# A change to a kernel

A Trainium2 kernel in raw Bass. Each change is traced through the code before it is run; then its result is given, and at the end why.

## The inputs

From the reference program:

~~~python
kernel_name = 'mk_lm_tower_d2_tok_ids512_r4_a0b03f'
~~~

The reference program's inputs, by name, type and shape:

~~~text
x: int32 [4, 512]
itok_BS_0_4999: int32 [4, 512]
fside_BS_numeric_value: float32 [4, 512]
mask_BS_i1_0: int32 [4, 512]
L0_tok_event_table: float32 [5000, 128]
L0_tok_value_table: float32 [1250, 128]
L0_tok_w1: float32 [1, 64]
L0_tok_b1: float32 [64]
L0_tok_w2: float32 [64, 128]
L0_tok_b2: float32 [128]
L0_attn_Wq: float32 [128, 128]
L0_attn_bq: float32 [128]
L0_attn_Wk: float32 [128, 128]
L0_attn_bk: float32 [128]
L0_attn_Wv: float32 [128, 128]
L0_attn_bv: float32 [128]
L0_attn_Wo: float32 [128, 128]
L0_attn_bo: float32 [128]
L0_ffn_Wq: float32 [128, 1024]
L0_ffn_bq: float32 [1024]
L0_ffn_keys: float32 [8, 2, 64, 64]
L0_ffn_w_down: float32 [4096, 128]
L0_ffn_w_up: float32 [4096, 128]
L1_attn_w_q: float32 [128, 512]
L1_attn_w_k: float32 [128, 512]
L1_attn_w_v: float32 [128, 512]
L1_attn_w_out: float32 [512, 128]
L1_attn_b_out: float32 [128]
L1_ffn_gate_weight: float32 [128, 16]
L1_ffn_w1: float32 [16, 128, 128]
L1_ffn_b1: float32 [16, 128]
L1_ffn_w2: float32 [16, 128, 128]
L1_ffn_b2: float32 [16, 128]
~~~

## The kernel

This version passes the check below. Parts that the changes do not touch are left out, as marked.

~~~python
import concourse.bass as bass
from concourse import mybir
from contextlib import ExitStack
def tower(nc, x_idx, val_idx, num_rows, mask_idx, event_table, value_table, tok_w1, tok_b1, tok_w2b2,
          a0_wqkv, a0_bqkv, a0_wo, a0_bo, pk_wqT, pk_bq, pk_keys, pk_down, pk_up,
          a1_wq, a1_wk, a1_wv, a1_wo, a1_bo, moe_gate, moe_w1, moe_b1, moe_w2, moe_b2, out):
    F32, F16, F32R = mybir.dt.float32, mybir.dt.float16, mybir.dt.float32r
    I32, U32, U16 = mybir.dt.int32, mybir.dt.uint32, mybir.dt.uint16
    ALU, ACT, AX = mybir.AluOpType, mybir.ActivationFunctionType, mybir.AxisListType
    ds = bass.ds
    P = 128
    B, S, D = 4, 512, 128
    TPB = S // P
    NT = B * TPB
    EPS = 1e-5
    HD = tok_w1.shape[0]
    H = 8
    UNITS = H * TPB
    DH0 = D // H
    AUG = 32
    HPG = P // AUG
    DH1 = 64
    NK, TOP = 64, 8
    HK = H * TOP
    NU, NV = 128, 32
    HALF = P // 2
    GT = 16
    GP = HALF // GT
    T2 = HALF // 2
    P_UNIT = 1024.0
    NG = NV // 4
    IG = 4
    NE, CAP = 16, S // 16 * 2
    EP = 32
    EMB = (0, 4, 5, 6)
    VD, VP = GP - 1, GP + 1
    LOGITS = (0, 1, 6)
    KEY_BANKS = (1, 2, 3, 0)
    FIRST_QKV = (4, 5, 6, 7)
    DRAIN_QKV = (7, 6, 0, 1)
    EARLY_GATHERS = 13
    KT_EARLY = 4
    GATED = 10
    with ExitStack() as ctx:
        def sb(name, shape, dt=F32):
            return ctx.enter_context(nc.sbuf_tensor(name, shape, dt))
        def sem(name):
            return ctx.enter_context(nc.semaphore(name))
        bank = [ctx.enter_context(nc.psum_tensor(f"bank{i}", [P, 512], F32))[:, :] for i in range(2)]
        quad = ctx.enter_context(nc.psum_tensor("quad", [P, 4, 512], F32))
        bank += [quad[:, i, :] for i in range(4)]
        bank += [ctx.enter_context(nc.psum_tensor(f"bank{i}", [P, 512], F32))[:, :] for i in (6, 7)]
        uvpT16 = bank[7].bitcast(F16)[:, 256:256 + 4 * P].rearrange("p (n t) -> p n t", n=4)
        h = sb("h", [P, NT * D])
        ident = sb("ident", [P, P])
        ones = sb("ones", [P, P])
        table_out = sb("table_out", [1, 2])
        mhalf = sb("mhalf", [P, TPB])
        def h_tile(t):
            return h[:, ds(t * D, D)]
        stats = sb("stats", [P, TPB, 6])
        mv = sb("mv", [P, TPB, 2])
        veps = sb("veps", [P, TPB])
# ... lines 64 to 83 left out
        class Scope:
            def __init__(self):
                self.stack = ExitStack()
            def sb(self, name, shape, dt=F32):
                return self.stack.enter_context(nc.sbuf_tensor(name, shape, dt))
            def close(self):
                self.stack.close()
# ... lines 91 to 101 left out
                    self.rspread = sc.sb(n + "_rspread", [P, TPB, HPG, AUG])
                    self.rT = sc.sb(n + "_rT", [P, S])
                else:
                    self.en = sc.sb(n + "_en", [P, 3, S])
                    self.rowsum = sc.sb(n + "_rowsum", [P, 4])
                    self.rrec = sc.sb(n + "_rrec", [P, 4])
        num_b, tanhT = wd_t[0:HD, 0:B * S], wd_t[0:HD + 1, B * S:2 * B * S]
        ev_rows, vv_rows = wu_t[:, 0:NT * D], wu_t[:, NT * D:2 * NT * D]
        idx_e = sb("idx_e", [P, NT], I32)
        idx_v = sb("idx_v", [P, NT], I32)
        mask_i = sb("mask_i", [P, NT], I32)
        mask_f = sb("mask_f", [P, NT])
        w1c = sb("w1c", [HD, 1])
        b1c = sb("b1c", [HD, 1])
        sB = Scope()
        mB = AttentionMemory("a0", sB, 1, True)
        oT0 = sB.sb("oT0", [P, H // HPG, S])
        qkv0 = sB.sb("qkv0", [P, TPB, 3 * D])
        q_aug = sB.sb("q_aug", [P, TPB * H, AUG])
        k_aug = sB.sb("k_aug", [P, TPB * H, AUG])
        q_st = sB.sb("q_st", [P, TPB * H, 4, AUG])
        k_st = sB.sb("k_st", [P, TPB * H, 2, 2, AUG])
        HALF_UNITS = UNITS // 2
        R_BANK = (7, 2)
        st0 = sB.sb("st0", [P, 12, TPB, H])
        dev, dev2, k2, q2 = [q_st[:, :, n, 0:DH0].rearrange("p (h j) d -> p j h d", j=TPB) for n in range(4)]
        q4 = qkv0[:, :, 0:D].rearrange("p j (h d) -> p j h d", h=H)
        k4 = qkv0[:, :, D:2 * D].rearrange("p j (h d) -> p j h d", h=H)
        key_load = q_st[:].rearrange("p n q a -> p (n q a)")
        wqT_s, keys_s, bqb_s = [key_load[:, n * 1024:(n + 1) * 1024].rearrange("p (h d) -> p h d", h=H) for n in range(3)]
        qa = q_aug[:].rearrange("p (h j) a -> p j h a", j=TPB)
        ka = k_aug[:].rearrange("p (h j) a -> p j h a", j=TPB)
        both = [P, TPB * H // 2, 2, AUG]
        sB.close()
        sC = Scope()
        relu_in_t = sC.sb("relu_in", [P, 2, NV, P])
        vals_t = sC.sb("vals", [P, NV * P])
        vals = vals_t[:].rearrange("p (v t) -> p v t", v=NV)
        one_u = sC.sb("one_u", [P, T2, NU, 2], F16)
        one_v = sC.sb("one_v", [P, T2, NV, 2], F16)
        w_v = sC.sb("w_v", [P, T2, 2, 2, NV, 2], F16)
        g_sb = sC.sb("g_sb", [P, 3, GT * NV])
        sC.sb("attention_tail", [P, 1664])
        iota_u = sC.sb("iota_u", [P, NU, 2], F16)
        iota_v = sC.sb("iota_v", [P, NV, 2], F16)
        middle = sC.sb("middle", [P, 1])
        iota8 = sC.sb("iota8", [P, TOP, HK], F16)
# ... lines 149 to 166 left out
        def half(q):
            return slice(q * UNITS // 2, (q + 1) * UNITS // 2)
        def weigh_args(t, c, k, weights):
            tok = slice(c * GT + k * GT // 2, c * GT + (k + 1) * GT // 2)
            return (vals.rearrange("p v (q t) -> p v q t", q=2)[:, :, :, tok],
                    relu_in_t[:, t % 2].rearrange("p v (q t) -> p v q t", q=2)[:, :, :, tok],
                    weights.rearrange("p (t q v) -> p v q t", q=2, v=NV), ALU.mult)
        def xnT_tile(t):
            return xnT[:, (t % TPB) * P:(t % TPB + 1) * P]
# ... lines 176 to 180 left out
        QP = H // 2
# ... lines 182 to 208 left out
        emb_masked = sem("emb_masked")
        r_spread, rT_ps, rT_sb = sem("sums_spread"), sem("sumsT_in_psum"), sem("sumsT_in_sbuf")
        out_dma = sem("out_dma")
        class LN:
            def __init__(self, n):
                self.var = sem(n + "_var_ready")
                self.rstd = sem(n + "_rstd_ready")
                self.xn = sem(n + "_xn_ready")
                self.ps = sem(n + "_xnT_in_psum")
                self.sb = sem(n + "_xnT_in_sbuf")
        lnB, lnC, lnD, lnE = LN("lnB"), LN("lnC"), LN("lnD"), LN("lnE")
        class ATT:
            def __init__(self, n, mem, oT, group, scale):
# ... lines 222 to 228 left out
                self.tr = sem(n + "_expT_in_psum")
                self.hi = sem(n + "_expT_hi")
                self.lo = sem(n + "_expT_lo")
                self.pv = sem(n + "_pv_done")
                self.ots = sem(n + "_outT_in_sbuf")
                self.proj = sem(n + "_projected")
                self.add = sem(n + "_h_added")
        a0, a1 = ATT("a0", mB, oT0, HPG, 1.0), ATT("a1", mD, oT1, 1, DH1 ** -0.5)
        qkv_ps, qkv_sb = sem("qkv_in_psum"), sem("qkv_in_sbuf")
        squares, dev_rdy, k_aug_rdy = sem("squares"), sem("q_centred"), sem("k_aug_ready")
# ... lines 239 to 297 left out
        def _(pool):
            nc.gpsimd.memset(ident[:], 0.0)
            nc.gpsimd.memset(ones[:], 1.0)
            nc.gpsimd.memset(mhalf[:], -0.5)
            nc.gpsimd.memset(ones_r[:].bitcast(F32), 1.0)
            pool.drain()
            nc.gpsimd.affine_select(out=ident[:], in_=ident[:], compare_op=ALU.not_equal, fill=1.0, base=0,
                                    pattern=[[-1, P]], channel_multiplier=1).then_inc(consts, 1)
            def gather(first, stop):
                for n in range(first, stop):
                    t, (rows, idx, table) = n // 2, ((ev_rows, idx_e, event_table), (vv_rows, idx_v, value_table))[n % 2]
                    nc.gpsimd.indirect_dma_start(
                        out=rows[:, t * D:(t + 1) * D], out_offset=None, in_=table,
                        in_offset=bass.IndirectOffsetOnAxis(ap=idx[:, t:t + 1].bitcast(U32), axis=0)).then_inc(gath[t // TPB], 16)
            pool.wait_ge(ld_idx, 32)
            gather(0, EARLY_GATHERS)
            def rstd_step(ln, i, n):
                pool.wait_ge(ln.var, i + 1)
                nc.gpsimd.tensor_tensor(rstd[:, 0:n], veps[:, 0:n], mhalf[:, 0:n], ALU.pow).then_inc(ln.rstd, 1)
            def spread_sums(b, g):
                pool.wait_ge(a0.rc, 2 * b + g + 1)
                if not (isinstance(b, int) and b == 0 and g == 0):
                    pool.wait_ge(rT_ps, 2 * b + g)
                for_rows = [P, HPG, TPB, AUG]
                nc.gpsimd.tensor_tensor(mB.rspread[:].rearrange("p j a n -> p a j n"),
                                        mB.rrec[:, g * HALF_UNITS:(g + 1) * HALF_UNITS].rearrange("p (a j) -> p a j", j=TPB)
                                        .unsqueeze(3).to_broadcast(for_rows),
                                        ones[:, 0:AUG].unsqueeze(1).unsqueeze(1).to_broadcast(for_rows),
                                        ALU.mult).then_inc(r_spread, 1)
            def normalise(a, b):
                m = a.mem
                for s in range(UNITS):
                    pool.wait_ge(a.rc, b * UNITS + s + 1)
                    if s >= 3:
                        pool.wait_ge(a.tr, b * UNITS + s - 2)
                    nc.gpsimd.tensor_tensor(m.en[:, s % 3, :], m.e[:, s % 3, :],
                                            m.rrec[:, s % 4:s % 4 + 1].to_broadcast([P, S]),
                                            ALU.mult).then_inc(a.nr, 1)
# ... lines 336 to 346 left out
            nc.gpsimd.iota(iota8[:], [[1, TOP], [0, HK]], base=0, channel_multiplier=0,
                           allow_small_or_imprecise_dtypes=True)
            nc.gpsimd.tensor_copy(ident16[:], ident[:])
            nc.gpsimd.memset(middle[:], 0.5 - NV)
            pool.drain()
            nc.gpsimd.tensor_scalar(iota_v[:], iota_u[:, 0:NV], 0.5, None, ALU.add)
            nc.gpsimd.memset(psp[:], 0.0).then_inc(consts, 1)
            def weigh_second(t):
                for n, (c, k, slot) in enumerate(((0, 0, 2), (0, 1, 0), (1, 1, 1), (2, 1, 0), (3, 1, 1))):
                    pool.wait_ge(g_cp, t * VP + n + 1)
                    if n == 0:
                        pool.wait_ge(relu_rdy, (t + 1) * NG)
                        pool.wait_ge(onehot, (t + 1) * GP)
                    nc.gpsimd.tensor_tensor(*weigh_args(t, c, k, g_sb[:, slot, :])).then_inc(vals_pool, 1)
            def split_p(t):
                both = [P, 2, HK]
                pool.wait_ge(z_rdy, t + 1)
                nc.gpsimd.tensor_tensor(p32[:].rearrange("p (h k) -> p h k", h=H), pe_[:],
                                        pz[:, 2].unsqueeze(2).to_broadcast([P, H, TOP]), ALU.mult).then_inc(p_done, 1)
                pool.drain()
                if t:
                    pool.wait_ge(uvpT_ps, t)
                nc.gpsimd.tensor_copy(uvp[:, 2], p32[:].unsqueeze(1).to_broadcast(both))
                pool.drain()
                nc.gpsimd.tensor_tensor(uvp[:, 3], p32[:].unsqueeze(1).to_broadcast(both), uvp[:, 2],
                                        ALU.subtract).then_inc(p_split, 1)
            def normalise_xn(i):
                if i:
                    pool.wait_ge(lnC.ps, i * TPB)
                pool.drain()
                for j in range(TPB):
                    last = nc.gpsimd.tensor_scalar(xn[:, j, :], h_tile(i * TPB + j), mv[:, j, 0:1], rstd[:, j:j + 1],
                                                   ALU.subtract, ALU.mult)
                last.then_inc(lnC.xn, 1)
# ... lines 381 to 397 left out
        def _(act):
            def copy_xnT(ln, i, n=S, src=None, dst=None):
                act.wait_ge(ln.ps, i + 1)
                nc.scalar.copy(xnT[:, 0:n] if dst is None else dst,
                               bank[7][:, 0:n]).then_inc(ln.sb, 1)
            def copy_rT(b, g):
                act.wait_ge(rT_ps, 2 * b + g + 1)
                nc.scalar.copy(mB.rT[:], bank[R_BANK[g]][:, :]).then_inc(rT_sb, 1)
            def attention(a, b, next_ln=None, n=None, dst=None, tail=None, early_ln=None):
                m = a.mem
                def exp(s):
                    act.wait_ge(a.mx, b * UNITS + s + 1)
                    if s >= 3:
                        act.wait_ge(a.tr if a is a0 else a.nr, b * UNITS + s - 2)
                    sum_at = s if a is a0 else s % 4
                    nc.scalar.activation(m.e[:, s % 3, :], bank[LOGITS[s % 3]][:, :], ACT.Exp,
                                         bias=m.negmax[:, s % 4:s % 4 + 1],
                                         accum_out=m.rowsum[:, sum_at:sum_at + 1]).then_inc(a.ex, 1)
                def expT_hi(s):
                    hd, j = s // TPB, s % TPB
                    act.wait_ge(a.tr, b * UNITS + s + 1)
                    if j == 0 and hd >= 2:
                        act.wait_ge(a.pv, b * UNITS + TPB * (hd - 1))
                    nc.scalar.copy(m.eT[:, hd % 2, 0, :, j * P:(j + 1) * P],
                                   bank[2 + s % 2].rearrange("p (c n) -> p c n", c=TPB)).then_inc(a.hi, 1)
                def outT(g):
                    act.wait_ge(a.pv, b * UNITS + TPB * a.group * (g + 1))
                    nc.scalar.copy(a.oT[:, g, :], bank[4 + g % 2]).then_inc(a.ots, 1)
                for s in range(UNITS + 9):
                    if s < UNITS:
                        exp(s)
                    if 0 <= s - 3 < UNITS:
                        expT_hi(s - 3)
                    done = s - 8
                    if a is not a0 and done > 0 and done % (TPB * a.group) == 0:
                        outT(done // (TPB * a.group) - 1)
                    if a is a0 and s == HALF_UNITS + 5:
                        copy_rT(b, 0)
                    if s == UNITS + 4 and next_ln is not None:
                        copy_xnT(next_ln, b + 1 if n is None else n, dst=dst)
                    if s == UNITS - 2 and early_ln is not None:
                        copy_xnT(early_ln, b + 1)
                    if tail is not None:
                        tail(s)
            act.wait_ge(ld_tok, 80)
            for b in range(B):
                nc.scalar.activation(tanhT[0:HD, b * S:(b + 1) * S], num_b[:, b * S:(b + 1) * S], ACT.Tanh,
                                     bias=b1c[:, 0:1], scale=w1c[:, 0:1]).then_inc(tanh_done, 1)
            def copy_kT(b, n):
                act.wait_ge(augT_ps, b * 2 * H + n + 1)
                nc.scalar.copy(mB.kT[:, 0, n, :], bank[n % 4][:, :]).then_inc(augT_act, 1)
            def heads0(b, before=None):
                act.wait_ge(qkv_sb, b * TPB + TPB)
                nc.scalar.square(k2, k4).then_inc(squares, 1)
                nc.scalar.copy(ka[:, :, :, 0:DH0], k4)
                nc.scalar.activation(table_out[:, 0:1], ones[0:1, 0:1], ACT.Sqrt)
                if before is not None:
                    copy_rT(before, 1)
                act.wait_ge(dev_rdy, b + 1)
                nc.scalar.square(dev2, dev).then_inc(squares, 1)
                nc.scalar.square(q2, q4).then_inc(squares, 1)
                act.drain()
                act.wait_ge(k_aug_rdy, b + 1)
                nc.scalar.copy(k_st[:, half(0), :, 0, :].bitcast(F32R), k_aug[:, half(0)].unsqueeze(2).to_broadcast(both)).then_inc(st_hi, 1)
                act.wait_ge(sig2, b + 1)
# ... lines 463 to 482 left out
            act.wait_ge(consts, 1)
            copy_xnT(lnB, 0)
            for n in range(2):
                act.wait_ge(kw_ps, n + 1)
# ... lines 487 to 492 left out
            with act.Fori(0, B - 1) as b:
                attention(a0, b, early_ln=lnB)
                heads0(b + 1, b)
            def copy_xnT_tile(t):
                copy_xnT(lnC, t, P, dst=xnT_tile(t))
            def copy_scores(t):
                if t >= 2:
                    act.wait_ge(idx_rdy, t - 1)
                for q in range(2):
                    act.wait_ge(sc_ps, t * 2 + q + 1)
                    nc.scalar.copy(sc[:, t % 2, 4 * q:4 * q + 4].rearrange("p h a n -> p (h a n)"),
                                   bank[q][:, :]).then_inc(sc_sb, 1)
            def relu_inner(t, first, last):
                if first == 0 and t >= 2:
                    act.wait_ge(vals_rdy, (t - 1) * VD)
                    act.wait_ge(vals_pool, (t - 1) * VP)
                for g in range(first, last):
                    act.wait_ge(in_ps, t * NG + g + 1)
                    nc.scalar.activation(relu_in_t[:, t % 2, IG * g:IG * g + IG, :],
                                         bank[g % 2][:, :].rearrange("p (v t) -> p v t", v=IG),
                                         ACT.Relu, scale=1.0 / P_UNIT).then_inc(relu_rdy, 1)
            def expand_indices(t):
                act.wait_ge(idx_rdy, t + 1)
                if t:
                    act.wait_ge(ij_rdy, t)
                for s in range(2):
                    each = i8[:, :, s, :].rearrange("p h a -> p a h").unsqueeze(3).to_broadcast([P, TOP, H, TOP])
                    if s:
                        last = nc.scalar.activation(i8e[:, s], each, ACT.Identity, bias=middle[:, 0:1])
                    else:
                        nc.scalar.mul(i8e[:, s], each, 2.0)
                last.then_inc(i8e_rdy, 1)
            def softmax_exp(t):
                act.wait_ge(best, t + 1)
                nc.scalar.activation(pe_[:], pe_[:], ACT.Exp).then_inc(pexp, 1)
            def copy_uvpT(t):
                act.wait_ge(uvpT_ps, t + 1)
                if t >= 2:
                    act.wait_ge(onehot, (t - 1) * GP)
                for q in range(2):
                    rows = slice(q * HALF, (q + 1) * HALF)
                    src = uvpT16[rows, :, q * HALF:(q + 1) * HALF]
                    nc.scalar.copy(uv[rows, t % 2], src[:, 0:2])
                    last = nc.scalar.copy(psp[rows, t % 2, :, :, q, :].rearrange("p t k a -> p k t a"),
                                          src[:, 2:4].rearrange("p k (t a) -> p k t a", a=2))
                last.then_inc(uvpT_sb, 1)
            def copy_weights(t, first, last):
                for c in range(first, last):
                    act.wait_ge(g_ps, t * GP + c + 1)
                    if c == 0:
                        nc.scalar.copy(g_sb[:, 2, :], quad[:, 0, :]).then_inc(g_cp, 1)
                    if c >= 2:
                        act.wait_ge(vals_pool, t * VP + c)
                    nc.scalar.copy(g_sb[:, c % 2, :], quad[:, 2 * (c % 2) + 1, :]).then_inc(g_cp, 1)
            def first_scores(s):
                if s == UNITS + 4:
                    copy_xnT_tile(0)
                if s == UNITS + 6:
                    copy_scores(0)
            attention(a0, B - 1, tail=first_scores)
            copy_rT(B - 1, 1)
            copy_xnT_tile(1)
            copy_scores(1)
# ... lines 556 to 582 left out
            def heads1(b):
                for n in range(NP1):
                    act.wait_ge(p1_ps, b * NP1 + n + 1)
                    src = bank[n % 4][:, :]
                    if n < QP:
                        nc.scalar.mul(mD.qT[0:DH1, 2 * n, :], src[0:DH1, :], a1.scale)
                        nc.scalar.mul(mD.qT[DH1:P, 2 * n + 1, :], src[DH1:P, :], a1.scale).then_inc(p1_hi, 1)
                    elif n < QP + H:
                        nc.scalar.copy(mD.kT[:, 0, n - QP, :], src).then_inc(p1_hi, 1)
                    else:
                        nc.scalar.copy(mD.v[:, n - QP - H, :, 0:DH1],
                                       src.rearrange("p (h d) -> p h d", h=H)).then_inc(p1_hi, 1)
            copy_xnT(lnD, 0)
            heads1(0)
            with act.Fori(0, B - 1) as b:
# ... lines 598 to 600 left out
            for b in range(1, B):
                copy_xnT(lnE, b, dst=xnT_all[:, b * S:(b + 1) * S])
            act.wait_ge(lg_exp_in, 1)
            nc.scalar.activation(logit, logit, ACT.Exp).then_inc(lg_exp, 1)
            def gelu(b, e):
                act.wait_ge(hid_ps, b * NE + e + 1)
                if isinstance(b, int) and b == 0 and e < 2:
                    pass
                else:
                    act.wait_ge(y_ps, b * NE + e - 1)
                nc.scalar.activation(hidT[:, e % 2, :], bank[e % 2][:, :], ACT.Gelu_apprx_tanh,
                                     bias=b1e[:, e:e + 1]).then_inc(hid_sb, 1)
            def keep_y0(e):
                act.wait_ge(y_ps, e + 1)
                nc.scalar.copy(y0[:, e, :], bank[2 + e % 2]).then_inc(y0_sb, 1)
# ... lines 616 to 629 left out
        def _(dve):
            V = nc.vector
            def ln_stats(ln, first, n):
                for j in range(n):
                    V.bn_stats(stats[:, j, :], h_tile(first + j))
                dve.drain()
                for j in range(n):
                    V.bn_aggr(mv[:, j, :], stats[:, j, :])
                dve.drain()
                V.tensor_scalar(veps[:, 0:n], mv[:, 0:n, 1], EPS, None, ALU.add).then_inc(ln.var, 1)
            def ln_scale(ln, i, first, n):
                if ln is lnE and i:
                    dve.wait_ge(ln.ps, i)
                dve.wait_ge(ln.rstd, i + 1)
                for j in range(n):
                    last = V.tensor_scalar(xn[:, j, :], h_tile(first + j), mv[:, j, 0:1], rstd[:, j:j + 1],
                                           ALU.subtract, ALU.mult)
                last.then_inc(ln.xn, 1)
            def layer_norm(ln, i, first, n):
                ln_stats(ln, first, n)
                ln_scale(ln, i, first, n)
            def outT0(b, g):
                dve.wait_ge(rT_sb, 2 * b + g + 1)
                dve.wait_ge(a0.pv, b * UNITS + (g + 1) * HALF_UNITS)
                V.tensor_tensor(oT0[:, g, :], bank[4 + g % 2], mB.rT[:], ALU.mult).then_inc(a0.ots, 1)
            def attention(a, b, next_ln=None, n=None, early_ln=None, drained=None):
                m = a.mem
                n = b + 1 if n is None else n
                def rowmax(s):
                    dve.wait_ge(a.qk, b * UNITS + s + 1)
                    V.tensor_reduce(m.negmax[:, s % 4:s % 4 + 1], bank[LOGITS[s % 3]][:, :], AX.X, ALU.max,
                                    negate=True).then_inc(a.mx, 1)
                def invert(s):
                    dve.wait_ge(a.ex, b * UNITS + s + 1)
                    if s >= 4:
                        dve.wait_ge(a.nr, b * UNITS + s - 3)
                    V.reciprocal(m.rrec[:, s % 4:s % 4 + 1], m.rowsum[:, s % 4:s % 4 + 1]).then_inc(a.rc, 1)
                def invert_half(g):
                    dve.wait_ge(a.ex, b * UNITS + (g + 1) * HALF_UNITS)
                    cols = slice(g * HALF_UNITS, (g + 1) * HALF_UNITS)
                    V.reciprocal(m.rrec[:, cols], m.rowsum[:, cols]).then_inc(a.rc, 1)
                def expT_lo(s):
                    hd, j = s // TPB, s % TPB
                    dve.wait_ge(a.hi, b * UNITS + s + 1)
                    part = m.eT[:, hd % 2, :, :, j * P:(j + 1) * P]
                    V.tensor_tensor(part[:, 1], bank[2 + s % 2].rearrange("p (c n) -> p c n", c=TPB),
                                    part[:, 0].bitcast(F32), ALU.subtract).then_inc(a.lo, 1)
                for s in range(UNITS + 4):
                    if s < UNITS:
                        rowmax(s)
                    if a is not a0 and 0 <= s - 1 < UNITS:
                        invert(s - 1)
                    if a is a0 and s in (HALF_UNITS + 1, UNITS + 1):
                        invert_half(s // HALF_UNITS - 1)
                    if a is a0 and s == HALF_UNITS + 9:
                        outT0(b, 0)
                    if drained is not None:
                        drained(s)
                    if 0 <= s - 4 < UNITS:
                        expT_lo(s - 4)
                    if s == UNITS - 8 and early_ln is not None:
                        ln_stats(early_ln, n * TPB, TPB)
                    if s == UNITS - 5 and early_ln is not None:
                        ln_scale(early_ln, n, n * TPB, TPB)
                    if s == UNITS and next_ln is not None:
                        ln_stats(next_ln, n * TPB, TPB)
                    if s == UNITS + 2 and next_ln is not None:
                        ln_scale(next_ln, n, n * TPB, TPB)
            def residual(a, b):
                dve.wait_ge(a.proj, b + 1)
                V.tensor_tensor(h[:, ds(b * S, S)], h[:, ds(b * S, S)], bank[6], ALU.add).then_inc(a.add, 1)
# ... lines 701 to 710 left out
            def embed_numbers(b):
                dve.wait_ge(emb_ps, b + 1)
                V.tensor_tensor(h[:, b * S:(b + 1) * S].rearrange("p (j d) -> p j d", j=TPB),
                                bank[EMB[b]][:, :].rearrange("p (j d) -> p j d", j=TPB),
                                mask_f[:, b * TPB:(b + 1) * TPB].unsqueeze(2).to_broadcast([P, TPB, D]),
                                ALU.mult).then_inc(emb_masked, 1)
            def embed(b):
                span = slice(b * S, (b + 1) * S)
                dve.wait_ge(gath[b], 16 * 2 * TPB)
                V.tensor_tensor(ev_rows[:, span], ev_rows[:, span], vv_rows[:, span], ALU.add)
                dve.drain()
                V.tensor_tensor(h[:, span], h[:, span], ev_rows[:, span], ALU.add).then_inc(h_ready, 1)
                dve.drain()
            def add_bias(b, j, banks):
                dve.wait_ge(qkv_ps, b * TPB + j + 1)
                V.tensor_tensor(qkv0[:, j, :], bank[banks[j]][:, 0:3 * D], bqkv0[:], ALU.add).then_inc(qkv_sb, 1)
            def heads0(b, before=None):
                def wide(s):
                    return st0[:, s].unsqueeze(3).to_broadcast([P, TPB, H, DH0])
# ... lines 730 to 740 left out
                V.tensor_tensor(dev, q4, wide(0), ALU.subtract).then_inc(dev_rdy, 1)
                if before is not None:
                    outT0(before, 1)
                dve.drain()
# ... lines 745 to 751 left out
                def k_low(q):
                    dve.wait_ge(st_hi, 4 * b + q + 1)
                    V.tensor_tensor(k_st[:, half(q), :, 1, :].bitcast(F32R), k_aug[:, half(q)].unsqueeze(2).to_broadcast(both),
                                    k_st[:, half(q), :, 0, :], ALU.subtract).then_inc(st_lo, 1)
# ... lines 756 to 774 left out
                V.engine_nop().then_inc(aug, 1)
                if before is not None:
                    residual(a0, before)
                for q in range(2):
                    dve.wait_ge(st_hi, 4 * b + q + 3)
# ... lines 780 to 782 left out
                for a in range(HPG):
                    lo = a * AUG + DH0
                    last = V.tensor_tensor(mB.v[:, :, a:H:HPG, lo:lo + DH0],
                                           qkv0[:, :, 2 * D:].rearrange("p j (g a d) -> p j g a d", a=HPG, d=DH0)[:, :, :, a, :],
                                           mB.v[:, :, a:H:HPG, lo - DH0:lo].bitcast(F32), ALU.subtract)
                last.then_inc(v0_lo, 1)
                for n in range(1, H, 2):
                    dve.wait_ge(augT_ps, b * 2 * H + H + n + 1)
                    V.tensor_copy(mB.qT[:, n, :], bank[n % 4][:, :]).then_inc(augT_dve, 1)
            def keyb_low():
                for n in range(2):
                    dve.wait_ge(kw_sb, n + 3)
                    cols = slice(n * 512, (n + 1) * 512)
                    V.tensor_tensor(keyb[32:33, cols], bank[KEY_BANKS[2 + n]][0:1, :], keyb[0:1, cols].bitcast(F32),
                                    ALU.subtract).then_inc(kb_lo, 1)
# ... lines 798 to 807 left out
            def biases(b):
                def at(s):
                    if s in (UNITS, UNITS + 1):
                        for j in range(2 * (s - UNITS), 2 * (s - UNITS) + 2):
                            add_bias(b, j, DRAIN_QKV)
                return at
            with dve.Fori(0, B - 1) as b:
                attention(a0, b, early_ln=lnB, drained=biases(b + 1))
                heads0(b + 1, b)
            attention(a0, B - 1, lnC, 0)
            outT0(B - 1, 1)
            def half_max(t):
                dve.wait_ge(sc_sb, 2 * t + 2)
                for n in range(2 * H):
                    last = V.max(m8[:, n // 2, n % 2, :], sc[:, t % 2, n // 2, n % 2, :])
                last.then_inc(m8_rdy, 1)
            def half_index(t, first, stop):
                if first == 0:
                    dve.wait_ge(m8_rdy, t + 1)
                    if t:
                        dve.wait_ge(i8e_rdy, t)
                for n in range(first, stop):
                    last = V.max_index(i8[:, n // 2, n % 2, :], m8[:, n // 2, n % 2, :], sc[:, t % 2, n // 2, n % 2, :])
                if stop == 2 * H:
                    last.then_inc(idx_rdy, 1)
            def pair_scores():
                V.tensor_tensor(pair_s[:], m8[:, :, 0, :].unsqueeze(3).to_broadcast([P, H, TOP, TOP]),
                                m8[:, :, 1, :].unsqueeze(2).to_broadcast([P, H, TOP, TOP]), ALU.add).then_inc(pair_rdy, 1)
            def pair_max(t):
                dve.wait_ge(pair_rdy, t + 1)
                for n in range(H):
                    last = V.max(b8[:, n, :], pair_s[:, n].rearrange("p a b -> p (a b)"))
                last.then_inc(b8_rdy, 1)
            def pair_index(t):
                dve.wait_ge(b8_rdy, t + 1)
                if t:
                    dve.wait_ge(p_done, t)
                V.tensor_tensor(pe_[:], b8[:], b8[:, :, 0:1].to_broadcast([P, H, TOP]),
                                ALU.subtract).then_inc(best, 1)
                for n in range(H):
                    last = V.max_index(bi[:, n, :], b8[:, n, :], pair_s[:, n].rearrange("p a b -> p (a b)"))
                last.then_inc(bi_rdy, 1)
            def positions(t):
                flat = bi[:].rearrange("p h k -> p (h k)")
                dve.wait_ge(bi_rdy, t + 1)
                V.tensor_scalar(bab[:, 1], flat, TOP - 1, None, ALU.bitwise_and)
                V.tensor_scalar(bab[:, 0], flat, 3, None, ALU.logical_shift_right).then_inc(bab_rdy, 1)
                dve.wait_ge(pexp, t + 1)
                V.tensor_reduce(pz[:, 0], pe_[:], AX.X, ALU.add).then_inc(z_sum, 1)
# ... lines 857 to 891 left out
            def token_pairs(row, n, values):
                return row.rearrange("p (t a) -> p t a", a=2).unsqueeze(2).to_broadcast([P, n, values, 2])
            def one_v_half(t, q):
                n = T2 // 2
                span = slice(q * n, (q + 1) * n)
                dve.wait_ge(uvpT_sb, t + 1)
                V.tensor_tensor(one_v[:, span], iota_v[:].unsqueeze(1).to_broadcast([P, n, NV, 2]),
                                token_pairs(uv[:, t % 2, 1, q * HALF // 2:(q + 1) * HALF // 2], n, NV),
                                ALU.is_equal).then_inc(one_v_rdy, 1)
            def one_hots(t):
                dve.wait_ge(one_v_rdy, 2 * t + 2)
                V.tensor_tensor(w_v[:].rearrange("p t k q v a -> p t (k q) v a"),
                                one_v[:].unsqueeze(2).to_broadcast([P, T2, 4, NV, 2]),
                                psp[:, t % 2].rearrange("p t k q a -> p t (k q) a").unsqueeze(3).to_broadcast([P, T2, 4, NV, 2]),
                                ALU.mult)
                n = GT // 2
                for c in range(GP):
                    V.tensor_tensor(one_u[:, c * n:(c + 1) * n], iota_u[:].unsqueeze(1).to_broadcast([P, n, NU, 2]),
                                    token_pairs(uv[:, t % 2, 0, c * GT:(c + 1) * GT], n, NU),
                                    ALU.is_equal).then_inc(onehot, 1)
            def weigh(t, c):
                dve.wait_ge(g_ps, t * GP + c + 1)
                if c == 1:
                    dve.wait_ge(relu_rdy, (t + 1) * NG)
                V.tensor_tensor(*weigh_args(t, c, 0, quad[:, 2 * (c % 2), :])).then_inc(vals_rdy, 1)
            def ffn_residual(t):
                dve.wait_ge(ffn_ps, t + 1)
                V.tensor_tensor(h_tile(t), h_tile(t), bank[6][:, 0:D], ALU.add).then_inc(ffn_add, 1)
            dve.wait_ge(consts, 2)
            for t in range(2):
# ... lines 922 to 926 left out
                if t == 0:
                    residual(a0, B - 1)
                    dve.drain()
                positions(t)
# ... lines 931 to 962 left out
            def heads1(b, before=None):
                for n in range(NP1):
                    if n == QP + H and before is not None:
                        residual(a1, before)
                    dve.wait_ge(p1_hi, b * NP1 + n + 1)
# ... lines 968 to 977 left out
                    else:
                        part = mD.v[:, n - QP - H, :, :]
                        V.tensor_tensor(part[:, :, DH1:P], src.rearrange("p (h d) -> p h d", h=H),
                                        part[:, :, 0:DH1].bitcast(F32), ALU.subtract).then_inc(p1_lo, 1)
            layer_norm(lnD, 0, 0, TPB)
            heads1(0)
# ... lines 984 to 1024 left out
            def add_y0(e):
                for j in range(TPB):
                    last = V.scalar_tensor_tensor(h[:, j * D:(j + 1) * D], y0[:, e, j * D:(j + 1) * D],
                                                  gN[:, j * P + e:j * P + e + 1], h[:, j * D:(j + 1) * D],
                                                  ALU.mult, ALU.add)
                return last
# ... lines 1031 to 1046 left out
                                                   ALU.mult, ALU.add)
                    dve.drain()
                V.engine_nop().then_inc(seq_done, 1)
            for e in range(spare * (B - 1), NE):
                last = add_y0(e)
            last.then_inc(seq_done, 1)
        @block.tensor
        def _(pe):
            mm, tp = nc.tensor.matmul, nc.tensor.transpose
            def transpose_xn(ln, i, n=TPB):
                pe.wait_ge(ln.xn, i + 1)
                for j in range(n):
                    last = tp(bank[7][:, j * P:(j + 1) * P], xn[:, j, :], ident[:])
                last.then_inc(ln.ps, 1)
            def transpose_sums(b, g):
                pe.wait_ge(r_spread, 2 * b + g + 1)
                for j in range(TPB):
                    last = tp(bank[R_BANK[g]][:, j * P:(j + 1) * P], mB.rspread[:, j].rearrange("p a n -> p (a n)"), ident[:])
                last.then_inc(rT_ps, 1)
            def attention(a, b, logits, next_ln=None, n=None, tail=None, early_ln=None, drained=None):
                m = a.mem
                def expT(s):
                    pe.wait_ge(a.ex if a is a0 else a.nr, b * UNITS + s + 1)
                    if s >= 2:
                        pe.wait_ge(a.lo, b * UNITS + s - 1)
                    source = m.e if a is a0 else m.en
                    for c in range(TPB):
                        last = tp(bank[2 + s % 2][:, c * P:(c + 1) * P], source[:, s % 3, c * P:(c + 1) * P], ident[:])
                    last.then_inc(a.tr, 1)
                def pv(s):
                    hd, c = s // TPB, s % TPB
                    g = hd // a.group
                    if c == 0:
                        pe.wait_ge(a.lo, b * UNITS + TPB * (hd + 1))
                    if s % (TPB * a.group) == 0 and g >= 2:
                        pe.wait_ge(a.ots, b * a.groups + g - 1)
                    for part in range(2):
                        last = mm(bank[4 + g % 2], m.v[:, c, hd, :], m.eT[:, hd % 2, part, c, :],
                                  start=(hd % a.group == 0 and c == 0 and part == 0),
                                  stop=(hd % a.group == a.group - 1 and c == TPB - 1 and part == 1))
                    last.then_inc(a.pv, 1)
                for s in range(UNITS + 8):
                    if s < UNITS:
                        if s >= 3:
                            pe.wait_ge(a.ex, b * UNITS + s - 2)
                        logits(s)
                    if drained is not None:
                        drained(s)
                    if 0 <= s - 3 < UNITS:
                        expT(s - 3)
                    if s >= 8:
                        pv(s - 8)
                    if a is a0 and s == HALF_UNITS + 4:
                        transpose_sums(b, 0)
                    if a is a0 and s == UNITS + 4:
                        pe.wait_ge(a.lo, b * UNITS + UNITS - 1)
                        transpose_sums(b, 1)
                    if s == UNITS - 4 and early_ln is not None:
                        if a is a0:
                            pe.wait_ge(rT_sb, 2 * b + 1)
                        transpose_xn(early_ln, b + 1)
                    if s == UNITS + 3 and next_ln is not None:
                        transpose_xn(next_ln, b + 1 if n is None else n)
                    if tail is not None:
                        tail(s)
            def project(a, b, wo, bo, beside=None):
                pe.wait_ge(a.ots, b * a.groups + a.groups)
                for j in range(TPB):
                    dst = bank[6][:, j * D:(j + 1) * D]
                    for g in range(a.groups):
                        mm(dst, a.oT[:, g, j * P:(j + 1) * P], wo(g), start=(g == 0), stop=False)
                    last = mm(dst, ones[0:1, :], bo, start=False, stop=True)
                    if j == TPB - 1:
                        last.then_inc(a.proj, 1)
                    elif beside is not None:
                        beside(j)
            pe.wait_ge(ld_tok, 80)
            pe.wait_ge(tanh_done, B + 1)
            for b in range(B):
                for j in range(TPB):
                    last = mm(bank[EMB[b]][:, j * D:(j + 1) * D], tanhT[:, b * S + j * P:b * S + (j + 1) * P], w2b2[:],
                              start=True, stop=True)
                last.then_inc(emb_ps, 1)
            pe.wait_ge(ld_pk, 48)
            for k, lhs in enumerate((wqT_s, bqb_s)):
                if k:
# ... lines 1133 to 1142 left out
            def logits0(s):
                hd, j = s // TPB, s % TPB
                mm(bank[LOGITS[s % 3]][:, :], mB.qT[:, hd, j * P:(j + 1) * P], mB.kT[:, 0, hd, :],
                   start=True, stop=True).then_inc(a0.qk, 1)
            def project0(b):
                project(a0, b, lambda g: wo0[:, g, :], bo0[:])
            def qkv_product(j, banks):
                mm(bank[banks[j]][:, 0:3 * D], xnT[:, j * P:(j + 1) * P], wqkv0[:], start=True, stop=True).then_inc(qkv_ps, 1)
            def qkv_products(b):
                def at(s):
                    if s == UNITS - 1:
                        pe.wait_ge(lnB.sb, b + 2)
                        qkv_product(0, DRAIN_QKV)
                    if s == UNITS:
                        pe.wait_ge(a0.ex, b * UNITS + UNITS - 2)
                        qkv_product(1, DRAIN_QKV)
                    if s == UNITS + 1:
                        for j in (2, 3):
                            pe.wait_ge(a0.ex, b * UNITS + UNITS + j - 3)
                            qkv_product(j, DRAIN_QKV)
                return at
            def heads0(b, before=None):
                if before is None:
                    pe.wait_ge(lnB.sb, b + 1)
                    pe.wait_ge(emb_masked, B)
                    for j in range(TPB):
                        qkv_product(j, FIRST_QKV)
                if before is not None:
                    pe.wait_ge(qkv_sb, b * TPB + 2)
                    project0(before)
                pe.wait_ge(qkv_sb, b * TPB + TPB)
                if before is not None:
                    pe.wait_ge(rT_sb, 2 * before + 2)
                for n in range(2 * H):
                    if before is None and n == 0:
# ... lines 1178 to 1186 left out
                    for j in range(TPB):
                        row = n % H * TPB + j
                        src = q_st[:, row, :, :].rearrange("p q a -> p (q a)") if n >= H else \
                            k_st[:, row, :, :, :].rearrange("p q r a -> p (q r a)")
                        last = tp(bank[n % 4][:, j * P:(j + 1) * P], src, ident[:])
                    last.then_inc(augT_ps, 1)
                pe.wait_ge(v0_lo, b + 1)
# ... lines 1194 to 1197 left out
            with pe.Fori(0, B - 1) as b:
                attention(a0, b, logits0, early_ln=lnB, drained=qkv_products(b))
                heads0(b + 1, b)
            def transpose_tile(t):
                pe.wait_ge(lnC.xn, t // TPB + 1)
                if t >= 2:
                    pe.wait_ge(uvpT_sb, max(min(t - 1, 2), t - 2))
                tp(bank[7][:, 0:P], xn[:, t % TPB, :], ident[:]).then_inc(lnC.ps, 1)
            def score_products(t, inner_done):
                pe.wait_ge(lnC.sb, t + 1)
                if inner_done:
                    pe.wait_ge(relu_rdy, inner_done * NG)
                elif t:
                    pe.wait_ge(sc_sb, 2 * t)
                for q in range(2):
                    span = slice(q * 512, (q + 1) * 512)
                    mm(bank[q][:, :], xnT_tile(t), keyw[:, span], start=True, stop=False)
                    mm(bank[q][:, :], ones_r[:], keyb[:, span], start=False, stop=True).then_inc(sc_ps, 1)
            def scores(t, inner_done):
                transpose_tile(t)
                score_products(t, inner_done)
            def first_scores(s):
                if s == UNITS + 3:
                    transpose_tile(0)
                if s == UNITS + 5:
                    pe.wait_ge(a0.ex, B * UNITS)
                    score_products(0, 0)
            attention(a0, B - 1, logits0, tail=first_scores)
            project0(B - 1)
            pe.wait_ge(rT_sb, 2 * B)
            pe.wait_ge(consts, 2)
            pe.wait_ge(ld_exp, 32)
            def transpose_uvp(t):
                pe.wait_ge(uv_rdy, t + 1)
                pe.wait_ge(p_split, t + 1)
                if t:
                    pe.wait_ge(uvpT_sb, t)
                for n in range(4):
                    last = tp(uvpT16[:, n], uvp[:, n].rearrange("p q k -> p (q k)"), ident16[:])
                last.then_inc(uvpT_ps, 1)
            def inner(t, newest):
                for g in range(NG):
                    if newest is not None and g < 2:
                        pe.wait_ge(sc_sb, newest * 2 + g + 1)
                    else:
                        pe.wait_ge(relu_rdy, t * NG + g - 1)
                    for q in range(IG):
                        last = mm(bank[g % 2][:, q * P:(q + 1) * P], wd[:, IG * g + q, :], xnT_tile(t),
                                  start=True, stop=True)
                    last.then_inc(in_ps, 1)
# ... lines 1248 to 1266 left out
            def combine(t):
                pe.wait_ge(vals_rdy, (t + 1) * VD)
                pe.wait_ge(vals_pool, (t + 1) * VP)
                if t:
                    pe.wait_ge(ffn_add, t)
                for v in range(NV):
                    last = mm(bank[6][:, 0:D], vals[:, v, :], wu[:, v, :], start=(v == 0), stop=(v == NV - 1))
                last.then_inc(ffn_ps, 1)
# ... lines 1275 to 1290 left out
            def logits1(s):
                hd, j = s // TPB, s % TPB
                for part in range(2):
                    last = mm(bank[LOGITS[s % 3]][:, :], mD.qT[:, hd, j * P:(j + 1) * P], mD.kT[:, part, hd, :],
                              start=(part == 0), stop=(part == 1))
                last.then_inc(a1.qk, 1)
            def project1(b, beside=None):
                pe.wait_ge(ld_wo1, 16)
                project(a1, b, lambda g: wo1[:, g, :], bo1[:], beside)
            def heads1(b, before=None):
                pe.wait_ge(lnD.sb, b + 1)
                for n in range(NP1):
                    if n == QP + H and before is not None:
                        project1(before)
                    if n >= 4:
# ... lines 1306 to 1319 left out
            def transpose_early(j):
                if j in (0, 2):
                    b = 1 + j // 2
                    pe.wait_ge(lnE.sb, b)
                    transpose_xn(lnE, b)
            attention(a1, B - 1, logits1, lnE, 0)
            project1(B - 1, transpose_early)
            def gate(b):
                pe.wait_ge(lnE.sb, b + 1)
                for j in range(TPB):
                    last = mm(bank[6][:, (j * B + b) * NE:(j * B + b + 1) * NE],
                              xnT_all[:, b * S + j * P:b * S + (j + 1) * P], gate_w[:], start=True, stop=True)
                last.then_inc(lg_ps, 1)
# ... lines 1333 to 1340 left out
            def up(b, e):
                if not (isinstance(b, int) and b == 0 and e < 2):
                    pe.wait_ge(hid_sb, b * NE + e - 1)
                mm(bank[e % 2][:, :], w1e[:, e, :], xnT_all[:, ds(b * S, S)], start=True, stop=True).then_inc(hid_ps, 1)
            def down(b, e):
                pe.wait_ge(hid_sb, b * NE + e + 1)
                for j in range(TPB):
                    last = mm(bank[2 + e % 2][:, j * D:(j + 1) * D], hidT[:, e % 2, j * P:(j + 1) * P], w2e[:, e, :],
                              start=True, stop=True)
                last.then_inc(y_ps, 1)
            def b2_term(b):
                if b >= 2:
                    pe.wait_ge(y_add, b - 1)
                for j in range(TPB):
                    last = mm(bank[4 + b % 2][:, j * D:(j + 1) * D], gT[b * EP:(b + 1) * EP, j * P:(j + 1) * P],
                              b2e[b * EP:(b + 1) * EP, :], start=True, stop=True)
                last.then_inc(b2_ps, 1)
            up(0, 0)
            pe.wait_ge(aff_rdy, 1)
            for j in range(TPB):
                last = tp(bank[7][:, j * P:(j + 1) * P], aff[:, j].rearrange("p b e -> p (b e)"), ident[:])
            last.then_inc(affT_ps, 1)
            for e in range(NE):
# ... lines 1364 to 1368 left out
                if e == GATED:
                    pe.wait_ge(gT_rdy, 1)
                    for j in range(TPB):
                        last = tp(bank[6][:, j * P:(j + 1) * P], gT[:, j * P:(j + 1) * P], ident[:])
                    last.then_inc(gN_ps, 1)
                if e > GATED and e - GATED <= B:
# ... lines 1375 to 1383 left out
_OUT = ((4, 512, 128), "float32")
def kernel(**inputs):
# ... lines 1386 to 1389 left out
    P, H, NK = 128, 8, 64
    c = np.ascontiguousarray
    def twice(w):
        return c(np.broadcast_to(w.reshape(P, 8, 1, 64), (P, 8, 2, 64))).reshape(P, 1024)
    def by_distance(w):
        w = w.reshape(64, 2, 32, P)
        return c(np.stack([w[:, 0, ::-1], w[:, 1]], 1)).reshape(P, 32, P)
# ... lines 1397 to 1435 left out
    aps = {k: nc.dram_tensor("in_" + k, a.shape, mybir.dt.from_np(a.dtype), kind="ExternalInput").ap()
           for k, a in arrays.items()}
    out = nc.dram_tensor("out_0", _OUT[0], mybir.dt.float32, kind="ExternalOutput").ap()
# ... lines 1439 to 1442 left out
~~~

## The check

Each version is built for the chip and then run in the instruction-level simulator with its race detector on. The run must end, and the outputs must be finite and agree with the reference within bounds. A version can fail by a data race, a semaphore race, a deadlock, NaN or inf, wrong values, a read of memory that it has not written, or a refusal by the build. The simulator fills memory that was never written with NaN and refuses most reads of bytes that still belong to an earlier tile.

## Change 1, to the kernel above

~~~diff
--- before.py
+++ after.py
@@ -37,7 +37,8 @@
     LOGITS = (0, 1, 6)
     KEY_BANKS = (1, 2, 3, 0)
     FIRST_QKV = (4, 5, 6, 7)
-    DRAIN_QKV = (7, 6, 0, 1)
+    DRAIN_QKV = (4, 6, 0, 1)
+    ET = (2, 3, 7)
     EARLY_GATHERS = 13
     KT_EARLY = 4
     GATED = 10
@@ -122,7 +123,7 @@
         q_st = sB.sb("q_st", [P, TPB * H, 4, AUG])
         k_st = sB.sb("k_st", [P, TPB * H, 2, 2, AUG])
         HALF_UNITS = UNITS // 2
-        R_BANK = (7, 2)
+        R_BANK = (2, 2)
         st0 = sB.sb("st0", [P, 12, TPB, H])
         dev, dev2, k2, q2 = [q_st[:, :, n, 0:DH0].rearrange("p (h j) d -> p j h d", j=TPB) for n in range(4)]
         q4 = qkv0[:, :, 0:D].rearrange("p j (h d) -> p j h d", h=H)
@@ -419,24 +420,24 @@
                     if j == 0 and hd >= 2:
                         act.wait_ge(a.pv, b * UNITS + TPB * (hd - 1))
                     nc.scalar.copy(m.eT[:, hd % 2, 0, :, j * P:(j + 1) * P],
-                                   bank[2 + s % 2].rearrange("p (c n) -> p c n", c=TPB)).then_inc(a.hi, 1)
+                                   bank[ET[s % 3]].rearrange("p (c n) -> p c n", c=TPB)).then_inc(a.hi, 1)
                 def outT(g):
                     act.wait_ge(a.pv, b * UNITS + TPB * a.group * (g + 1))
                     nc.scalar.copy(a.oT[:, g, :], bank[4 + g % 2]).then_inc(a.ots, 1)
                 for s in range(UNITS + 9):
                     if s < UNITS:
                         exp(s)
+                    if s == UNITS - 3 and early_ln is not None:
+                        copy_xnT(early_ln, b + 1)
+                    if a is a0 and s == HALF_UNITS + 5:
+                        copy_rT(b, 0)
                     if 0 <= s - 3 < UNITS:
                         expT_hi(s - 3)
                     done = s - 8
                     if a is not a0 and done > 0 and done % (TPB * a.group) == 0:
                         outT(done // (TPB * a.group) - 1)
-                    if a is a0 and s == HALF_UNITS + 5:
-                        copy_rT(b, 0)
                     if s == UNITS + 4 and next_ln is not None:
                         copy_xnT(next_ln, b + 1 if n is None else n, dst=dst)
-                    if s == UNITS - 2 and early_ln is not None:
-                        copy_xnT(early_ln, b + 1)
                     if tail is not None:
                         tail(s)
             act.wait_ge(ld_tok, 80)
@@ -672,7 +673,7 @@
                     hd, j = s // TPB, s % TPB
                     dve.wait_ge(a.hi, b * UNITS + s + 1)
                     part = m.eT[:, hd % 2, :, :, j * P:(j + 1) * P]
-                    V.tensor_tensor(part[:, 1], bank[2 + s % 2].rearrange("p (c n) -> p c n", c=TPB),
+                    V.tensor_tensor(part[:, 1], bank[ET[s % 3]].rearrange("p (c n) -> p c n", c=TPB),
                                     part[:, 0].bitcast(F32), ALU.subtract).then_inc(a.lo, 1)
                 for s in range(UNITS + 4):
                     if s < UNITS:
@@ -1067,11 +1068,15 @@
                 m = a.mem
                 def expT(s):
                     pe.wait_ge(a.ex if a is a0 else a.nr, b * UNITS + s + 1)
-                    if s >= 2:
-                        pe.wait_ge(a.lo, b * UNITS + s - 1)
+                    if s >= 3:
+                        pe.wait_ge(a.lo, b * UNITS + s - 2)
+                    if early_ln is not None and s == UNITS - 6:
+                        pe.wait_ge(early_ln.sb, b + 2)
+                    if a is a0 and s == HALF_UNITS + 2:
+                        pe.wait_ge(rT_sb, 2 * b + 1)
                     source = m.e if a is a0 else m.en
                     for c in range(TPB):
-                        last = tp(bank[2 + s % 2][:, c * P:(c + 1) * P], source[:, s % 3, c * P:(c + 1) * P], ident[:])
+                        last = tp(bank[ET[s % 3]][:, c * P:(c + 1) * P], source[:, s % 3, c * P:(c + 1) * P], ident[:])
                     last.then_inc(a.tr, 1)
                 def pv(s):
                     hd, c = s // TPB, s % TPB
@@ -1097,15 +1102,16 @@
                     if s >= 8:
                         pv(s - 8)
                     if a is a0 and s == HALF_UNITS + 4:
+                        pe.wait_ge(a.lo, b * UNITS + HALF_UNITS)
                         transpose_sums(b, 0)
                     if a is a0 and s == UNITS + 4:
                         pe.wait_ge(a.lo, b * UNITS + UNITS - 1)
                         transpose_sums(b, 1)
                     if s == UNITS - 4 and early_ln is not None:
-                        if a is a0:
-                            pe.wait_ge(rT_sb, 2 * b + 1)
+                        pe.wait_ge(a.lo, b * UNITS + UNITS - 8)
                         transpose_xn(early_ln, b + 1)
                     if s == UNITS + 3 and next_ln is not None:
+                        pe.wait_ge(a.lo, b * UNITS + UNITS - 2)
                         transpose_xn(next_ln, b + 1 if n is None else n)
                     if tail is not None:
                         tail(s)
@@ -1218,6 +1224,7 @@
                 score_products(t, inner_done)
             def first_scores(s):
                 if s == UNITS + 3:
+                    pe.wait_ge(a0.lo, B * UNITS - 2)
                     transpose_tile(0)
                 if s == UNITS + 5:
                     pe.wait_ge(a0.ex, B * UNITS)
~~~

### Trace

1. The diff, hunk by hunk.
 - Constants: `DRAIN_QKV` becomes (4, 6, 0, 1). The new `ET = (2, 3, 7)` gives the exp-transposes a third bank.
 - `R_BANK` becomes (2, 2), so both transposes of the row sums use bank 2.
 - ACT: `expT_hi` reads `bank[ET[s % 3]]`. `copy_xnT(early_ln)` moves from s == UNITS - 2 to UNITS - 3. It and `copy_rT(b, 0)` now come after `exp(s)` and before `expT_hi(s - 3)`.
 - DVE: `expT_lo` reads `bank[ET[s % 3]]`.
 - PE `expT`: the `a.lo` wait is relaxed by one unit, with new waits on `early_ln.sb` at unit UNITS - 6 and `rT_sb` at unit HALF_UNITS + 2. The output goes to `ET`.
 - PE loop: new `a.lo` waits stand before `transpose_sums(b, 0)`, the early transpose and the `next_ln` transpose. The old `rT_sb` wait before the early transpose goes away.
 - `first_scores`: a wait on `a0.lo` is added before `transpose_tile(0)`.

2. Numbers: H = 8 and TPB = 4, so UNITS = 32 and HALF_UNITS = 16. Bank 2 holds units 0, 3, ..., 15, 18, ..., 30. Bank 3 holds 1, 4, ..., 31. Bank 7 holds 2, 5, ..., 26, 29.

3. Is the three-bank rotation itself ordered? `expT(3)` reuses bank 2 and waits `a.lo` >= 32b + 1, meaning the low part of unit 0 is done. `expT_lo` waits `a.hi` for the same unit, so both readers are finished. `expT(5)` waits lo >= 3, which frees unit 2 in bank 7. `expT(31)` waits lo >= 29, which frees unit 28 in bank 3. The rotation is closed by `pe.wait_ge(a.lo, b * UNITS + s - 2)`.

4. Does the first write of bank 7, unit 2 of b = 0, meet earlier users? `heads0` on PE waits `lnB.sb`, which covers ACT's read of the first xnT. It also waits `qkv_sb` >= 4, which covers DVE's read of `FIRST_QKV[3]` = 7. Both precede the attention in PE's program. Parts of the PE `heads0` are left out, but the lines printed cover these two users.

5. Does `transpose_sums(b, 0)` collide in bank 2? It runs in PE trip s = 20, after `expT(17)`. The latest bank 2 unit is 15, and the new wait lo >= 32b + 16 says unit 15 was read by both engines. Can that wait be met? DVE runs `expT_lo(15)` in its trip 19, after `rowmax(19)`, which needs qk 20 from PE trip 19. ACT runs `expT_hi(15)` in its trip 18. All of that is available before PE trip 20 ends, so the write is ordered and the wait is reachable.

6. Next user of bank 2: `expT(18)`, in PE trip s = 21. It now has `if a is a0 and s == HALF_UNITS + 2: pe.wait_ge(rT_sb, 2 * b + 1)`. For b = 0 this needs `rT_sb` >= 1. The printed increment is in `copy_rT`, and its first call in trip b = 0 is `copy_rT(b, 0)` at ACT trip s == HALF_UNITS + 5 = 21.

7. What does ACT need to reach that call? In trip 21 the order is `exp(21)`, then the early copy (not taken), then `copy_rT(b, 0)`, then `expT_hi(18)`. The move puts the copy before `expT_hi(18)`, which breaks the loop through `a.tr` there. But `exp(21)` still comes first. It contains `if s >= 3: act.wait_ge(a.tr if a is a0 else a.nr, b * UNITS + s - 2)`. For a0, b = 0, s = 21 this is `a.tr` >= 19.

8. Which transpose makes `a.tr` equal 19? `expT(0)` gives 1, so 19 is given by `expT(18)`. That wait protects `m.e[:, 0, :]`, shared by units 18 and 21. So the cycle is:
 - PE at `expT(18)` waits `rT_sb` >= 1, given by ACT's `copy_rT(0, 0)`.
 - ACT at `exp(21)` waits `a.tr` >= 19, given by PE's `expT(18)`.
 ACT cannot pass a wait in its own program to reach a later copy, and PE's `a.tr` increment is on a transpose issued after the blocked wait.

9. Could an off-by-one open the cycle? `exp(20)` needs tr >= 18, given by `expT(17)` in PE trip 20, which has no such wait. `exp(21)` needs 19, exactly unit 18. A copy in ACT trip 20 after `exp(20)` would be outside the cycle, but the printed trip is 21. In the passing code `expT(18)` waited only for ex and lo, with `rT_sb` tested in PE trip 28, so no cycle existed.

10. Could another increment of `rT_sb` satisfy the wait at b = 0? The other printed calls are `copy_rT(before, 1)` inside `heads0(b + 1, b)` and `copy_rT(B - 1, 1)` after the last attention. Both lie after trip 21 of the first attention on ACT. `heads0(0)` has before = None and does not call it. Nothing printed supplies the count early.

11. The other new wait: `expT(26)` waits `early_ln.sb` >= b + 2. The copy sits in ACT trip 29 after `exp(29)`, which for a0 waits `a.tr` >= 27, the increment of `expT(26)`. The same cycle exists a second time for a0. For a1, `exp(29)` waits `a.nr`, which does not itself need `expT(26)`. Pool's `normalise` at unit 26 waits `a.tr` >= 24, so nr 27 is reachable there.

12. Remaining places, briefly. The early transpose into bank 7 waits lo >= 24, and the last bank 7 unit before it is 23. The `next_ln` transpose waits lo >= 30, covering unit 29. `transpose_sums(b, 1)` waits lo >= 31, covering unit 30. `DRAIN_QKV[0]` = 4 is written at PE trip 31, in the middle of the drain. Group 0 accumulates there in units 0 to 15, and `outT0(b, 0)` reads it at DVE trip 25. PE's `qkv_product(0)` waits `lnB.sb` >= b + 2, whose xn comes from DVE's `ln_scale` at trip 27, after `outT0` in DVE's program. DVE is strict FIFO per the Trainium skill's TensorE page, so that read lies behind the wait.

13. Weighing. The bank accesses up to unit 17 are ordered by printed waits, so no race or wrong value is found before the stop. In the first attention of layer 0, PE should stop at unit 18 and ACT at `exp(21)`. DVE and Pool then run dry behind them. The cycle depends on program order and exact counts, not on timing, so it is forecast on every schedule. The second cycle at units 26 and 29 would be met later. The forecast is a deadlock.

Verdict before the run: it deadlocks (chance of passing: 2 in 100).

### Result

The version deadlocked.

~~~text
DeadlockException: Deadlock detected!
simulate(): machine quiescent with 22 timeline(s) still parked — deadlock:
  core 0 I-1064: parked on SemWait { wait: SyncWait { sync_type: semaphore, id: 146, ant_name: Some("a0_expT_in_psum"), wait_mode: sem_ge_reg, wait_value: None, wait_reg: Some("Activation_tmp_1038") }, receive_overhead_ns: 8 }
  core 0 I-209: parked on SemWait { wait: SyncWait { sync_type: semaphore, id: 121, ant_name: Some("lnB_var_ready"), wait_mode: sem_ge_reg, wait_value: None, wait_reg: Some("Pool_tmp_206") }, receive_overhead_ns: 35 }
  core 0 I-3159: parked on SemWait { wait: SyncWait { sync_type: semaphore, id: 141, ant_name: Some("a0_logits_in_psum"), wait_mode: sem_ge_reg, wait_value: None, wait_reg: Some("DVE_tmp_3156") }, receive_overhead_ns: 7 }
  core 0 I-7350: parked on SemWait { wait: SyncWait { sync_type: semaphore, id: 119, ant_name: Some("sumsT_in_sbuf"), wait_mode: sem_ge_reg, wait_value: None, wait_reg: Some("PE_tmp_7336") }, receive_overhead_ns: 29 }
[cut]
~~~

## Trying a fix

Steps 7, 8 and 11 found it. The first line, `Activation_tmp_1038` on `a0_expT_in_psum`, fits `exp(21)`; `PE_tmp_7336` on `sumsT_in_sbuf` is `expT(18)`. Both ACT copies must precede their trip's `exp(s)`, which keeps the bank waits; the message is cut.

~~~diff
--- before.py
+++ after.py
@@ -426,10 +426,10 @@
                     nc.scalar.copy(a.oT[:, g, :], bank[4 + g % 2]).then_inc(a.ots, 1)
                 for s in range(UNITS + 9):
-                    if s < UNITS:
-                        exp(s)
                     if s == UNITS - 3 and early_ln is not None:
                         copy_xnT(early_ln, b + 1)
                     if a is a0 and s == HALF_UNITS + 5:
                         copy_rT(b, 0)
+                    if s < UNITS:
+                        exp(s)
                     if 0 <= s - 3 < UNITS:
                         expT_hi(s - 3)
~~~

Before `exp(21)`, `copy_rT(b, 0)` needs only PE trip 20, whose `a.lo` and `a.ex` counts come from ACT trips up to 20. Before `exp(29)`, the xnT copy needs PE trip 28 and DVE trip 27. Neither needs unit 18 or 26 transposed, so both cycles open. The remaining risk is Pool's left-out order of `rstd_step`, or a bank 7 or bank 4 user in left-out lines. The printed waits cover the known users, so passing is likely. Chance of passing: 87 in 100.

The patched version passed the check.

The pass confirms that both ACT copies are reachable before `exp(21)` and `exp(29)`; the patched version was not run on a chip. The patch cures the fault and keeps the three-bank rotation. It gives up issuing those exps ahead of the copies. What the cycles ask is that `copy_rT(b, 0)` comes before `exp(21)` and the xnT copy before `exp(29)`; the place after `exp(20)` named in step 9 meets that for `copy_rT` too. "Neither needs unit 18 or 26 transposed" holds only pair by pair: `copy_rT(b, 0)` does not need unit 18, and the xnT copy does not need unit 26. The xnT copy does need unit 18, because PE passes `expT(18)` in trip 21 before it reaches trip 28. Neither move was tested alone.

## Why change 1 failed

The deciding rule comes from the code: each engine must pass the waits in its own stream before it reaches a later increment. A copy that frees a bank for the next transpose therefore cannot stand behind a wait for that transpose.

The original kernel gave `expT(18)` no `rT_sb` wait. Its group 0 sums used bank 7, away from the exp-transposes.

A chip would hang too, since the waits are unsatisfiable.

The trace in hindsight. The forecast was right, and by the real cause. Steps 6 to 8 decided it, and they hold. Step 12 misplaces one point: PE trip 31 is the last trip that issues logits, so it stands before the drain of trips 32 to 39, not in its middle; the order that the step finds for bank 4 is not affected. The message confirms the semaphores on PE and ACT, and the starved DVE and Pool of step 13; it does not show the counts. The second cycle of step 11 was not run to; the patched version removes it together with the first, so no run shows it alone. Step 4 rested on the printed lines of PE `heads0` and could not read the left-out ones; the patched version, with the same bank use, showed no fault there.

To carry over. When an instruction gains a wait on another engine's increment, list every wait that stands before that increment in the other engine's stream, including waits for a different buffer. Check that none needs, directly or through a further engine, the increment of the waiting instruction or of one behind it in its stream.
